# A change to a kernel

A Trainium2 kernel in raw Bass. Each change is traced through the code before it is run; then its result is given, and at the end why.

## The inputs

The reference program's inputs, by name, type and shape:

~~~text
x: float32 [1250, 512]
src: int32 [20000]
dst: int32 [20000]
edge_weight: float32 [20000]
node_vec1: float32 [1250, 1]
L0_gnn_W: float32 [512, 512]
L1_gnn_f_w1: float32 [64, 16]
L1_gnn_f_b1: float32 [16]
L1_gnn_f_w2: float32 [16, 16]
L1_gnn_f_b2: float32 [16]
L1_gnn_s1_w: float32 [4, 16, 512]
L1_gnn_s1_b: float32 [4, 512]
L1_gnn_b1_w: float32 [4, 16, 512]
L1_gnn_b1_b: float32 [4, 512]
L1_gnn_wq: float32 [4, 512, 512]
L1_gnn_bq: float32 [4, 512]
L1_gnn_wk: float32 [4, 512, 512]
L1_gnn_bk: float32 [4, 512]
L1_gnn_wv: float32 [4, 512, 512]
L1_gnn_bv: float32 [4, 512]
L1_gnn_wo: float32 [4, 512, 512]
L1_gnn_bo: float32 [4, 512]
L1_gnn_s2_w: float32 [4, 16, 512]
L1_gnn_s2_b: float32 [4, 512]
L1_gnn_b2_w: float32 [4, 16, 512]
L1_gnn_b2_b: float32 [4, 512]
L1_gnn_m_w1: float32 [4, 512, 512]
L1_gnn_m_b1: float32 [4, 512]
L1_gnn_m_w2: float32 [4, 512, 512]
L1_gnn_m_b2: float32 [4, 512]
L2_gnn_eps: float32 [1]
L2_gnn_W1: float32 [512, 512]
L2_gnn_b1: float32 [512]
L2_gnn_gamma1: float32 [512]
L2_gnn_beta1: float32 [512]
L2_gnn_W2: float32 [512, 512]
L2_gnn_b2: float32 [512]
L2_gnn_gamma2: float32 [512]
L2_gnn_beta2: float32 [512]
L3_gnn_Ws: float32 [8, 512, 64]
L3_gnn_Wb: float32 [8, 64]
L3_gnn_a_w: float32 [8, 128]
L3_gnn_a_b: float32 [8]
~~~

## The kernel

This version passes the check below. Parts that the changes do not touch are left out, as marked.

~~~python
from contextlib import ExitStack
import numpy as np
import concourse.bass as bass
from concourse import mybir
ALU = mybir.AluOpType
ACT = mybir.ActivationFunctionType
AX = mybir.AxisListType
F32 = mybir.dt.float32
F32R = mybir.dt.float32r
BF16 = mybir.dt.bfloat16
F16 = mybir.dt.float16
I32 = mybir.dt.int32
NODES, DIM, EDGES = 1250, 512, 20000
TILE = 125
TILES = NODES // TILE
# ... lines 16 to 22 left out
CHUNKS = DIM // 128
# ... lines 24 to 27 left out
LAYERS1, HEADS1, HDIM1 = 4, 4, 128
# ... lines 29 to 32 left out
def packer(nc, start):
    at = [start]
    def place(name, shape, dtype):
        size = int(np.prod(shape[1:])) * (2 if dtype in (BF16, F16) else 4)
        t = nc.alloc_sbuf_tensor_at(name, shape, dtype, offset=SBUF_BASE + at[0])
        at[0] += -(-size // 32) * 32
        return t
    return place
def edge_layer(nc, fx, psum, src, dst, weight, count_rows, x, log_rows, w0, noise, f_w1, f_b1, f_w2, f_b2, bq, bk, b1):
    with ExitStack() as ctx:
        def sem(name):
            return ctx.enter_context(nc.semaphore(name))
# ... lines 45 to 57 left out
        kept = packer(nc, CONDS_AT + 5024)("counts_by_target_rows", [128, 2, NODES], F32)
# ... lines 59 to 69 left out
        place = packer(nc, VALUES_AT + 5248)
# ... lines 71 to 73 left out
        w_sb = [place(f"first_weight_{c}", [128, DIM], F32) for c in range(2)]
# ... lines 75 to 81 left out
        w_sb.append(place("first_weight_2", [128, DIM], F32))
        w_sb.append(packer(nc, CONDS_AT + 5024 + 10016)("first_weight_3", [128, DIM], F32))
        place = packer(nc, WORK_AT + TILES * DIM * 4)
        phase = place("noise_phase", [2 * FREQS, NODES], F32)
        turns = place("noise_turns", [2 * FREQS, NODES], F32)
        inner = packer(nc, WORK_AT + TILES * DIM * 4)("condition_inner", [COND, NODES], F32)
        absent = packer(nc, WORK_AT + TILES * DIM * 4 + 5024)("absent_counts", [128, TILES, 128], F32)
# ... lines 89 to 146 left out
        def _(sp):
# ... lines 148 to 156 left out
            sp.dma_start(phase[:, :], noise.rearrange("n a -> a n").broadcast_to([2 * FREQS, NODES])).then_inc(n_loaded, 16)
# ... lines 158 to 168 left out
            for q in range(GROUPS0):
                sp.wait_ge(unturn, 3 * q + 3)
                sp.dma_start(count_rows[q * 128:(q + 1) * 128, :], kept[:, q % 2, :]).then_inc(fx.counts_kept[q % 2], 16)
# ... lines 172 to 193 left out
        def _(dve):
# ... lines 195 to 293 left out
            def log_group(q):
# ... lines 295 to 299 left out
                dve.scalar_tensor_tensor(counts, counts, HDIM1 ** 0.5, absent[0:TILE], ALU.mult, ALU.add).then_inc(log_ready, 1)
            begin = load(dve, 0, 0)
            for b in range(BANDS):
                end, skew = load(dve, 1, b), load(dve, 2, b)
                with dve.Fori(begin, end) as n:
# ... lines 305 to 308 left out
                    for k in range(SETS):
                        dve.wait_ge(oh_free, n * SETS + (k + 1))
                        if k == 0:
                            v.tensor_tensor(plain, ids[0:TILE, b * BAND:(b + 1) * BAND].unsqueeze(1).broadcast_to([TILE, SETS, BAND]),
                                            cols[0:TILE, 1, bass.ds(t, SETS)].unsqueeze(2).broadcast_to([TILE, SETS, BAND]),
# ... lines 314 to 316 left out
                        if k == 0:
                            dve.wait_ge(band_half, n + 1)
                            v.tensor_tensor(
                                station[0:TILE, bass.ds(at, 1), :, 1:SPAN, :].rearrange("p a q k j -> p (a q) k j"),
                                plain.unsqueeze(2).broadcast_to([TILE, SETS, 3, BAND]),
                                parts[0:TILE, bass.ds(t, SETS), :].unsqueeze(3).broadcast_to([TILE, SETS, 3, BAND]),
# ... lines 323 to 453 left out
        def _(act):
            act.wait_ge(consts, 3)
            for k in range(SETS):
                nc.scalar.activation(kept[0:1, 0, k:k + 1], ones[0:1, 0:1], ACT.Copy).then_inc(oh_free, 1)
            act.wait_ge(ready, 1)
            def copy_unit(q, u):
# ... lines 460 to 463 left out
                nc.scalar.activation(kept[:, q % 2, 4 * u * TILE:4 * u * TILE + n], TURN_BANK[:, 0:n], ACT.Copy).then_inc(unturn, 1)
# ... lines 465 to 512 left out
SLOT_B_AT = SLOT_A_AT + 4 * 5024
VALUES_AT = SLOT_B_AT + 4 * 5024
WORK_AT = VALUES_AT + TILES * DIM * 4
WORK_SIZE = 33280
HEADW_AT = WORK_AT + WORK_SIZE
CONDS_AT = HEADW_AT + 8192
FIXED_AT = CONDS_AT + 5024 + 4096 + 4096 + 4096
LAST_AT = WORK_AT + TILES * DIM * 4 + 640
ROW_TAIL = 2 * CHUNKS * DIM * 4
PI = float(np.pi)
SPLIT_ROWS, LOW_ROWS = 48, 32
UNIT3 = HDIM1 ** 0.5
BEND3 = 0.8 * UNIT3
class LastWeights:
    def __init__(self, nc):
        place = packer(nc, WORK_AT + TILES * DIM * 4)
        self.bias_a = place("score_bias_row", [128, HEADS3], F32)
        place = packer(nc, LAST_AT)
        self.w_sb = place("projection_weights", [128, CHUNKS, DIM], F32)
        self.row_b = place("projection_bias_row", [128, DIM], F32)
        self.score_w = place("score_weights", [128, CHUNKS, SPLIT_ROWS], F32)
        self.score_b = place("score_biases", [128, SPLIT_ROWS], F32)
        self.score_rows = packer(nc, HEADW_AT + TILES * DIM * 4)("score_vector_rows", [128, 2, DIM], F32)
        self.logs = packer(nc, SLOT_A_AT)("logs_by_source", [128, TILES, NODES], F32)
        self.mask = packer(nc, HEADW_AT)("absent_edges_by_target", [128, TILES, NODES], BF16)
class Fixed:
    def __init__(self, nc):
        place = packer(nc, FIXED_AT)
        self.passed = nc.alloc_semaphore("waits_passed")
        self.counts_kept = [nc.alloc_semaphore(f"counts_kept_{k}") for k in range(2)]
        self.logs_kept = nc.alloc_semaphore("logs_kept")
        self.ident = place("identity", [128, 128], F32)
        self.ones = place("all_ones", [128, 128], F32)
        self.eps = place("norm_eps", [128, 1], F32)
        self.tiny = place("log_floor", [128, 1], F32)
        self.stats = place("norm_stats", [128, 2, 6], F32)
        self.moments = place("norm_moments", [128, 2, 2], F32)
        self.std = place("norm_std", [128, 2], F32)
        self.rstd = place("norm_rstd", [128, 2], F32)
        self.shift = place("norm_shift", [128, 2], F32)
        self.qkb = place("head_biases", [128, 3, LAYERS1 * HEADS1], F32)
        self.peak = place("row_peaks", [128, 2, 2], F32)
        self.mass = place("row_masses", [128, TILES, 3], F32)
        self.nodes = packer(nc, WORK_AT)("nodes", [128, TILES, DIM], F32)
        self.count_src = packer(nc, LOGS_AT)("counts", [128, TILES, WIDE], F32)
        self.count_dst = packer(nc, LOGS_AT)("counts_by_target", [128, TILES, WIDE], F32)
        self.before = packer(nc, HEADW_AT)("layer_input", [128, TILES, DIM], F32)
        self.weight_src = packer(nc, TURNED_AT)("weights", [128, TILES, WIDE], F32)
        self.cond = packer(nc, CONDS_AT)("condition_parts", [96, NODES], F32R)
        place = packer(nc, VALUES_AT + 2 * CHUNKS * DIM * 4 + 2944)
        self.factor = place("diagonal_factor", [128, 2], F32)
        self.diagonal = place("diagonal", [128, TILE], F32)
ROW_PARTS = ((0, 112), (112, TILE))
def wait_apart(eng, fx, sem, value):
    eng.wait_ge(sem, value)
    eng.sem_inc(fx.passed, 1)
def norm_stats(dve, fx, at, rows, own, own_value, var_ready):
    dve.bn_stats(fx.stats[0:TILE, at, :], rows).then_inc(own, 1)
    wait_apart(dve, fx, own, own_value)
    dve.bn_aggr(fx.moments[0:TILE, at, :], fx.stats[0:TILE, at, :]).then_inc(var_ready, 1)
def norm_std(nc, fx, at, std_ready):
    nc.scalar.activation(fx.std[0:TILE, at:at + 1], fx.moments[0:TILE, at, 1:2], ACT.Sqrt,
                         bias=fx.eps[0:TILE, :]).then_inc(std_ready, 1)
def norm_rows(dve, fx, at, out, rows, own, own_value):
    dve.reciprocal(fx.rstd[0:TILE, at:at + 1], fx.std[0:TILE, at:at + 1]).then_inc(own, 1)
    dve.wait_ge(own, own_value)
    return dve.tensor_scalar(out, rows, fx.moments[0:TILE, at, 0:1], fx.rstd[0:TILE, at:at + 1],
                             ALU.subtract, ALU.mult)
def three(pe, out, left, right, first, last):
    (lh, ll), (rh, rl) = left, right
    pe.matmul(out, lh, rh, start=first, stop=False, skip_group_check=True)
    pe.matmul(out, lh, rl, start=False, stop=False, skip_group_check=True)
    return pe.matmul(out, ll, rh, start=False, stop=last, skip_group_check=True)
def second_layer(nc, fx, psum, spill, count_rows, next_eps, wq, wk, wv, wo, m1, m2, bv, bo, b2, s1, sb1, t1, tb1, s2, sb2, t2, tb2):
    with ExitStack() as ctx:
        def sem(name):
            return ctx.enter_context(nc.semaphore(name))
        EARLY = 4
        place = packer(nc, TURNED_AT)
        y_h = place("turned_high", [128, CHUNKS, NODES], F32R)
        y_l = place("turned_low", [128, CHUNKS, NODES], F32R)
        slot_weights, slot_row, attended, other_first, queries, keys = [], [], [], [], [], []
        for q, at in (("a", SLOT_A_AT), ("b", SLOT_B_AT)):
            place = packer(nc, at)
            slot_weights.append([place(f"slot_{q}_{p}", [128, CHUNKS, DIM], F32R) for p in ("high", "low")])
            slot_row.append(place(f"slot_{q}_bias_row", [128, DIM], F32))
            place = packer(nc, at)
            attended.append(place(f"attended_turned_{q}", [128, HEADS1 - 1, NODES], F32))
            other_first.append([place(f"other_first_keys_{q}_{p}", [128, CUTS[0][1]], F32R) for p in ("high", "low")])
            place = packer(nc, at)
            queries.append([place(f"queries_{q}_{p}", [128, NODES], F32R) for p in ("high", "low")])
            keys.append([[place(f"keys_{q}_{k}_{p}", [128, z - a], F32R) for p in ("high", "low")] for k, (a, z) in enumerate(CUTS)])
# ... lines 605 to 610 stand in the diff
        vf = place("value_rows", [128, 2, DIM], F32)
        place = packer(nc, WORK_AT)
        prob = place("probabilities", [128, 2, NODES], F32)
        pt = place("turned_probability_parts", [128, 2, 2 * TILES, 128], BF16)
        place = packer(nc, WORK_AT + TILES * DIM * 4)
        parts = place("probability_parts", [128, 2, 2 * TILES, 128], BF16)
        other_last = [place(f"other_last_keys_{p}", [128, NODES - CUTS[2][0]], F32R) for p in ("high", "low")]
        early = packer(nc, HEADW_AT)("early_rows", [128, EARLY, DIM], F32)
        hw = packer(nc, HEADW_AT)("head_weights", [128, 2, 2, CHUNKS, HDIM1], F32R)
        place = packer(nc, CONDS_AT + 5024)
        sw = place("condition_weight_parts", [96, 2, DIM], F32R)
        raw = place("condition_weights", [32, 2, DIM], F32)
        stage = place("weight_stage", [128, 2, DIM], F32)
        pair_y = (y_h, y_l)
        def sem(name):
            return ctx.enter_context(nc.semaphore("L1_" + name))
        raw_loaded = sem("raw_loaded")
        conds_ready = sem("conds_ready")
        cond_own = sem("cond_own")
        stage_w0 = sem("stage_w0")
        stage_w1 = sem("stage_w1")
        split_high = sem("split_high")
# ... lines 633 to 639 stand in the diff
        var_ready = sem("var_ready")
        std_ready = sem("std_ready")
        finish_own = sem("finish_own")
        rstd_own = sem("rstd_own")
        y_ready = sem("y_ready")
        y_turned = sem("y_turned")
        y_high = sem("y_high")
        y_low = sem("y_low")
        v_prod = sem("v_prod")
        v_copied = sem("v_copied")
        v_sum = sem("v_sum")
        v_high = sem("v_high")
        v_low = sem("v_low")
        proj_prod = sem("proj_prod")
        proj_high = sem("proj_high")
        proj_low = sem("proj_low")
        qk_done = sem("qk_done")
        scored = sem("scored")
        peaked = sem("peaked")
        exped = sem("exped")
        inverted = sem("inverted")
        parts_clear = sem("probability_parts_clear")
        part_high = sem("probability_high")
        part_low = sem("probability_low")
        high_turned = [sem(f"high_turned_{k}") for k in range(2)]
        low_turned = [sem(f"low_turned_{k}") for k in range(2)]
        pv_done = sem("pv_done")
        o_done = sem("o_done")
        att_high = sem("att_high")
        att_low = sem("att_low")
        o_prod = sem("o_prod")
        x_biased = sem("x_biased")
        residual = sem("residual")
        h_prod = sem("h_prod")
        h_rows = sem("h_rows")
        h_high = sem("h_high")
        h_low = sem("h_low")
        m_prod = sem("m_prod")
        x_done = sem("x_done")
        x2_biased = sem("x2_biased")
        counts_loaded = sem("counts_loaded")
        eps_loaded = sem("next_eps_loaded")
        diagonal_own = sem("diagonal_step")
        stage_loaded = [stage_w0, stage_w1]
        GROUPS = TILES // 2
        FIRST_PROJECTIONS = ((0, 0), (1, 0), (0, 1), (1, 1), (1, 2), (0, 2))
        PROJECTIONS = ((1, 0), (0, 0), (1, 2), (0, 1), (1, 1), (0, 2))
        NEXT_AT = {3: 0, 5: 1, 6: 2, 8: 3, 9: 4}
        CUT_TILES = (5, 9, TILES)
        STEPS, LAG, DRAIN = TILES * HEADS1, 3, 2
        AFTER = TILES + 2
        HIDDEN_AT = {5: (0,), 6: (1,), 7: (2,), 8: (3,), 9: (4,), 10: (5,), 11: (6, 7), 12: (8,), 13: (9,)}
# ... lines 692 to 697 stand in the diff
            return (b + 1) % 2
        def attended_slot(b):
            return b % 2
        def output_bank(t):
            return bank(3 + t) if t < 3 else bank(3 if t % 2 else 7)
        def cols(t):
            return slice(t * TILE, (t + 1) * TILE)
        def norm_at(bp, s):
            if bp >= 0 and 0 <= s < TILES:
                return bp, 1, s
            if bp < LAYERS1 - 1 and 0 <= s - AFTER < TILES:
                return bp + 1, 0, s - AFTER
            return None
        def steps_of(bp, more):
            return range(DRAIN if bp >= 0 else AFTER, AFTER + TILES + (more if bp < LAYERS1 - 1 else 0))
        def kept_rows(t):
            return early[0:TILE, t, :] if t < EARLY else fx.nodes[0:TILE, t, :]
        def score_bank(h, i):
            return 3 * ((h + i) % 2)
        def projection_bank(h, c):
            if h == 0:
                return (3, 7)[c % 2]
            return score_bank(h, 1) if c == 4 else 7
        def projection_of(h, c):
            return (FIRST_PROJECTIONS if h == 0 else PROJECTIONS)[c]
        def keys_of(b, h, cut):
            if h % 2 == 1 and cut != 1:
                return other_first[attended_slot(b)] if cut == 0 else other_last
            return keys[scored_slot(b)][cut]
        def projected(b, h, c, part):
            w, cut = projection_of(h, c)
            return queries[scored_slot(b)][part][:, CUTS[cut][0]:CUTS[cut][1]] if w == 0 else keys_of(b, h, cut)[part][:, :]
        def projection_at(h, i):
            if i == 0 and h > 0:
                return h, 5
            return (h + 1, NEXT_AT[i]) if h < HEADS1 - 1 and i in NEXT_AT else None
        def weighted_bank(h, i):
            return 6 + i % 2 if h == HEADS1 - 1 else 6
        def by_tile(rows):
            return rows.rearrange("p (d n) -> p d n", n=TILE)
        def row_scores(dve, scores, i, T, scale):
            p = fx.peak[0:TILE, T % 2]
            dve.tensor_tensor_reduce(prob[0:TILE, T % 2, :], scores, fx.count_src[0:TILE, i, 0:NODES], scale, MASKED,
                                     ALU.add, ALU.max, p[:, 0:1]).then_inc(scored, 1)
            dve.wait_ge(scored, T + 1)
            dve.tensor_scalar(p[:, 1:2], p[:, 0:1], MASKED * 1e-5, -1.0, ALU.max, ALU.mult).then_inc(peaked, 1)
        def row_mass(dve, i, T):
            m = fx.mass[0:TILE, i]
            dve.wait_ge(exped, T + 1)
            dve.tensor_scalar(m[:, 1:2], m[:, 0:1], 1e-30, None, ALU.max).then_inc(inverted, 1)
            dve.wait_ge(inverted, 2 * T + 1)
            dve.reciprocal(m[:, 2:3], m[:, 1:2]).then_inc(inverted, 1)
        block = ctx.enter_context(nc.Block())
        @block.sync
        def _(sp):
            def weight(b, i, src):
                sp.wait_ge(w_ready, 24 * b + i + 1)
                sp.dma_start(stage[:, i % 2, :] if len(src.shape) == 2 else
                             stage[:, i % 2, :].rearrange("p (c n) -> p c n", c=CHUNKS), src).then_inc(stage_loaded[i % 2], 16)
            def rows_of(w, b, c):
                return w[b:b + 1, c * 128:(c + 1) * 128, :].rearrange("a p n -> (a p) n")
            def head_of(w, b, h):
                return w[b:b + 1, :, h * HDIM1:(h + 1) * HDIM1].rearrange("a (c p) n -> p (a c) n", p=128)
            def condition(b, mats, ph):
                if b > 0 or ph == 1:
                    sp.wait_ge(conds_ready, 2 * b + ph)
                for k, (w, bias) in enumerate(mats):
                    sp.dma_start(raw[0:COND, k, :], w[b:b + 1].rearrange("a c n -> (a c) n")).then_inc(raw_loaded, 16)
                    sp.dma_start(raw[COND:COND + 1, k, :], bias[b:b + 1, :]).then_inc(raw_loaded, 16)
            def bias_row(out, v, b, n):
# ... lines 768 to 773 stand in the diff
                    sp.wait_ge(scored, 40 * LAYERS1)
                    sp.wait_ge(fx.logs_kept, 32)
                by_tile = count_rows[0:NODES, :].rearrange("(t p) s -> p t s", p=TILE)
                for a, z in ROW_PARTS:
                    sp.dma_start(fx.count_dst[a:z, t0:t1_, 0:NODES], by_tile[a:z, t0:t1_]).then_inc(counts_loaded, 16)
            def block_inputs(b):
                condition(b, ((s1, sb1), (t1, tb1)), 0)
                for i in (0, 1):
                    weight(b, i, rows_of(wv, b, i))
                if b > 0:
                    sp.wait_ge(x2_biased, 10 * b)
                bias_row(slot_row[attended_slot(b)], bv, b, 3 * b)
                for i in (2, 3):
                    weight(b, i, rows_of(wv, b, i))
                for i in range(4):
                    weight(b, 4 + i, head_of((wk, wq)[i % 2], b, i // 2))
                for t0, t1_ in SPILLS:
                    sp.wait_ge(x_done, 10 * b + t1_)
                    for a, z in ROW_PARTS:
                        sp.dma_start(spill[b].rearrange("(t p) d -> p t d", p=TILE)[a:z, t0:t1_], fx.nodes[a:z, t0:t1_]).then_inc(x_spilled, 16)
            sp.wait_ge(w_ready, 2)
            for k in range(2):
                sp.wait_ge(fx.counts_kept[k], 8 * GROUPS0)
            block_inputs(0)
            for b in range(LAYERS1):
                kept = spill[b].rearrange("(t p) d -> p t d", p=TILE)
                for h in range(HEADS1):
                    for i in range(TILES):
                        T = 40 * b + 10 * h + i
                        sp.wait_ge(part_high, T + 1)
                        if T >= 2:
                            sp.wait_ge(pv_done, T - 1)
                        sp.dma_start_transpose(pt[:, T % 2, 0:TILES], parts[:, T % 2, 0:TILES].rearrange("p d n -> p (d n)")).then_inc(high_turned[T % 2], 16)
                        sp.wait_ge(part_low, T + 1)
                        sp.dma_start_transpose(pt[:, T % 2, TILES:], parts[:, T % 2, TILES:].rearrange("p d n -> p (d n)")).then_inc(low_turned[T % 2], 16)
                        if h < HEADS1 - 2 and i in (5, 8):
                            k = 8 + 2 * h + (i == 8)
                            weight(b, k, head_of((wk, wq)[k % 2], b, h + 2))
                        if h == HEADS1 - 2 and i in (5, 8):
# ... lines 813 to 830 stand in the diff
                for k, t in enumerate(range(EARLY, TILES, 2)):
                    for a, z in ROW_PARTS:
                        sp.dma_start(fx.nodes[a:z, t:t + 2], kept[a:z, t:t + 2]).then_inc(x_back[k], 16)
                if b == LAYERS1 - 1:
                    sp.dma_start(fx.factor[:, 0:1], next_eps.rearrange("(a b) -> a b", a=1).broadcast_to([128, 1])).then_inc(eps_loaded, 16)
                    target_counts(0)
                for i in (2, 3):
                    weight(b, 16 + i, rows_of(m1, b, i))
                for i in (0, 1):
                    weight(b, 20 + i, rows_of(m2, b, i))
                if b == LAYERS1 - 1:
                    target_counts(1)
                    target_counts(2)
                for i in (2, 3):
                    weight(b, 20 + i, rows_of(m2, b, i))
                if b < LAYERS1 - 1:
                    block_inputs(b + 1)
            sp.wait_ge(mod_ready, 20 * LAYERS1)
            sp.wait_ge(conds_ready, 2 * LAYERS1)
            first = spill[0].rearrange("(t p) d -> p t d", p=TILE)
            for k, (t0, t1_) in enumerate(SPILLS):
                for a, z in ROW_PARTS:
                    sp.dma_start(fx.before[a:z, t0:t1_], first[a:z, t0:t1_]).then_inc(x_back[k], 16)
            for k in range(len(SPILLS)):
                sp.wait_ge(x_back[k], 32 * LAYERS1 + 32)
            sp.wait_ge(counts_loaded, 32 * len(COUNT_PIECES))
        @block.gpsimd
        def _(pool):
            def split(b, i, high, low):
                st = stage[:, i % 2, :]
                wait_apart(pool, fx, stage_loaded[i % 2], 16 * (12 * b + i // 2 + 1))
                if len(high.shape) == 3:
                    st = st.rearrange("p (c n) -> p c n", c=CHUNKS)
                nc.gpsimd.tensor_copy(high, st).then_inc(split_high, 1)
                pool.wait_ge(split_high, 24 * b + i + 1)
                nc.gpsimd.tensor_tensor(low, st, high.bitcast(F32), ALU.subtract).then_inc(w_ready, 1)
            def condition(b, ph):
                if ph == 1:
                    wait_apart(pool, fx, raw_loaded, 64 * (2 * b + ph + 1))
                    nc.gpsimd.tensor_copy(sw[64:96], raw[:, :, :]).then_inc(cond_own, 1)
                    wait_apart(pool, fx, cond_own, 4 * b + 2 * ph + 1)
                    nc.gpsimd.tensor_copy(sw[0:32], raw[:, :, :]).then_inc(cond_own, 1)
                pool.wait_ge(cond_own, 4 * b + 2 * ph + 2)
                nc.gpsimd.tensor_tensor(sw[32:64], raw[:, :, :], sw[0:32].bitcast(F32), ALU.subtract).then_inc(conds_ready, 1)
                pool.wait_ge(conds_ready, 2 * b + ph + 1)
            for k in range(2):
                pool.wait_ge(fx.counts_kept[k], 8 * GROUPS0)
            pool.memset(raw[:, :, :], 0.0).then_inc(w_ready, 1)
            pool.wait_ge(w_ready, 1)
# ... lines 880 to 913 stand in the diff
                    for i in range(4):
                        split(b, 20 + i, second[0][:, i, :], second[1][:, i, :])
                    for t in range(7, TILES):
                        with_second_bias(t)
                b = bp + 1
                if b < LAYERS1:
                    value_weights = slot_weights[attended_slot(b)]
                    if b > 0:
                        pool.wait_ge(x2_biased, 10 * b)
                    condition(b, 0)
                    if b > 0:
                        pool.wait_ge(h_prod, 10 * b)
                    for i in range(4):
                        split(b, i, value_weights[0][:, i, :], value_weights[1][:, i, :])
                    if b > 0:
                        pool.wait_ge(residual, 10 * b)
                    for i in (0, 1):
                        split(b, 4 + i, hw[:, 0, 1 - i], hw[:, 1, 1 - i])
                    pool.wait_ge(bias_loaded, 48 * b + 16)
                    for i in range(TILES + 1):
                        if i < TILES:
                            pool.wait_ge(v_copied, 10 * b + i + 1)
                            nc.gpsimd.tensor_tensor(vf[0:TILE, i % 2, :], vf[0:TILE, i % 2, :], slot_row[attended_slot(b)][0:TILE, :],
                                                    ALU.add).then_inc(v_sum, 1)
                        if i >= 1:
                            t = i - 1
                            pool.wait_ge(v_high, 10 * b + t + 1)
                            nc.gpsimd.tensor_tensor(v_l[0:TILE, t, :], vf[0:TILE, t % 2, :], v_h[0:TILE, t, :],
                                                    ALU.subtract).then_inc(v_low, 1)
            for b in range(LAYERS1):
                between(b - 1)
                pool.wait_ge(v_low, 10 * b + 10)
                if b == 0:
                    pool.memset(parts[96:128], 0.0).then_inc(parts_clear, 1)
                    pool.wait_ge(parts_clear, 1)
                pool.memset(parts[:, :, :, TILE:128], 0.0).then_inc(parts_clear, 1)
                pool.wait_ge(parts_clear, b + 2)
                for h in range(HEADS1 - 1):
                    if h == 1:
                        pool.wait_ge(mod_ready, 20 * b + 10)
                        pool.wait_ge(w_ready, 24 * b + 2 + 8)
                        condition(b, 1)
                    for k in range(2):
                        i = 6 + 2 * h + k
                        pool.wait_ge(proj_prod, 24 * b + 6 * h + (5 + k if h > 0 else 6))
                        split(b, i, hw[:, 0, 1 - k], hw[:, 1, 1 - k])
                high, low = slot_weights[attended_slot(b)]
# ... lines 961 to 966 stand in the diff
        @block.tensor
        def _(pe):
            def modulation(b, ph, t):
                L = 20 * b + 10 * ph + t
                pe.wait_ge(conds_ready, 2 * b + ph + 1)
                if L >= 1:
                    pe.wait_ge(y_ready, L)
                for k in range(2):
                    mm = pe.matmul(bank(k)[0:TILE], fx.cond[:, cols(t)], sw[:, k, :], start=True, stop=True)
                mm.then_inc(mod_ready, 1)
            def turn_rows(b, ph, t):
                L = 20 * b + 10 * ph + t
                pe.wait_ge(y_ready, L + 1)
                if ph == 1 and t == 1:
                    pe.wait_ge(o_done, 40 * b + 39)
                if L >= 2:
                    pe.wait_ge(y_low, L - 1)
                for c in range(CHUNKS):
                    mm = pe.transpose(bank(4 * (t % 2) + 2)[:, c * TILE:(c + 1) * TILE], yr[0:TILE, t % 2, c * 128:(c + 1) * 128],
                                      fx.ident[0:TILE, 0:TILE])
                mm.then_inc(y_turned, 1)
            def rows_product(t, out, weights, split=None, attended=None):
                for c in range(CHUNKS):
                    if split is not None:
                        pe.wait_ge(w_ready, split + c + 1)
                    if attended is not None:
                        pe.wait_ge(att_low, attended + c + 1 + (t if c == CHUNKS - 1 else 0))
                    mm = three(pe, out[0:TILE], [p[:, c, cols(t)] for p in pair_y], [p[:, c, :] for p in weights],
                               c == 0, c == CHUNKS - 1)
                return mm
            def hidden_half(b, k):
                n, half = k // 2, k % 2
                if k == 0:
                    pe.wait_ge(w_ready, 24 * b + 20 + 2)
                if half == 0:
                    pe.wait_ge(y_low, 20 * b + 10 + 2 * n + 2)
                if n >= 1:
                    pe.wait_ge(h_rows, 20 * b + 4 * n - 2 + 2 * half)
                for j in (2 * half, 2 * half + 1):
                    for c in range(CHUNKS):
                        mm = three(pe, bank(4 + half)[:, 256 * (j % 2):256 * (j % 2) + 250],
                                   [p[:, c, j * 128:(j + 1) * 128] for p in slot_weights[scored_slot(b)]],
                                   [p[:, c, 250 * n:250 * n + 250] for p in pair_y], c == 0 and j % 2 == 0, c == CHUNKS - 1)
                mm.then_inc(h_prod, 1)
            def output_rows(b, t):
                if t == 0:
                    pe.wait_ge(scored, 40 * b + 39)
                elif t == 4:
                    pe.wait_ge(o_done, 40 * b + 40)
                elif t >= 3:
                    pe.wait_ge(residual, 10 * b + t - 1)
                rows_product(t, output_bank(t), slot_weights[attended_slot(b)], 24 * b + 12 + 2 if t == 0 else None, 13 * b).then_inc(o_prod, 1)
            def second_rows(b, t):
                pe.wait_ge(h_low, 5 * b + t // 2 + 1)
                if t == 0:
                    pe.wait_ge(w_ready, 24 * b + 24 + 2)
                pe.wait_ge(*((residual, 10 * b + 10) if t < 2 else (x_done, 10 * b + 10 + t - 1)))
                rows_product(t, bank(4 * (t % 2) + 3), slot_weights[attended_slot(b)]).then_inc(m_prod, 1)
            def value_rows(b, t):
                pe.wait_ge(y_low, 20 * b + t + 1)
                if t >= 2:
                    pe.wait_ge(v_copied, 10 * b + t - 1)
                elif b > 0:
                    pe.wait_ge(h_rows, 20 * b)
                rows_product(t, bank(4 + t % 2), slot_weights[attended_slot(b)], 24 * b + 2 if t == 0 else None).then_inc(v_prod, 1)
            def project(b, h, c):
                w, cut = projection_of(h, c)
                a, z = CUTS[cut]
                if h == 0:
                    if c == 0:
                        pe.wait_ge(w_ready, 24 * b + 6 + 2)
                    pe.wait_ge(y_low, 20 * b + CUT_TILES[cut])
                    pe.wait_ge(*((x_done, 10 * b + 9 + c) if c < 2 else (proj_low, 24 * b + c - 1)))
                else:
                    if c < 2:
                        pe.wait_ge(w_ready, 24 * b + 6 + 2 * h + 1 + c)
                    if c == 4:
                        pe.wait_ge(scored, 40 * b + 10 * h - 1)
                    else:
                        pe.wait_ge(proj_low, 24 * b + 6 * h + min(c, 4))
# ... lines 1047 to 1049 left out
                mm.then_inc(proj_prod, 1)
# ... lines 1051 to 1070 left out
            for b in range(LAYERS1):
                between(b - 1)
                def scores(h, i):
# ... lines 1074 to 1085 left out
                    mm.then_inc(qk_done, 1)
                def weighted(h, i):
# ... lines 1088 to 1090 left out
                    if h == HEADS1 - 1 and i > 0:
# ... lines 1092 to 1095 left out
                    for d in range(TILES):
                        mm = three(pe, bank(weighted_bank(h, i))[:, 0:TILE], [p[0:TILE, d, h * HDIM1:(h + 1) * HDIM1] for p in (v_h, v_l)],
                                   [pt[0:TILE, T % 2, k * TILES + d, 0:TILE] for k in range(2)], d == 0, d == TILES - 1)
                    mm.then_inc(pv_done, 1)
                pe.wait_ge(proj_low, 24 * b + 6)
                pe.wait_ge(v_copied, 10 * b + 10)
                for h in range(HEADS1):
# ... lines 1103 to 1110 left out
                weighted(HEADS1 - 1, TILES - 3)
                pe.wait_ge(scored, 40 * b + 40)
                between_step(b, 0)
                weighted(HEADS1 - 1, TILES - 2)
                between_step(b, 1)
                weighted(HEADS1 - 1, TILES - 1)
            between(LAYERS1 - 1)
        @block.scalar
        def _(act):
# ... lines 1120 to 1133 left out
            def projected_high(b, h, c):
                w, cut = projection_of(h, c)
                wait_apart(act, fx, proj_prod, 24 * b + 6 * h + c + 1)
                nc.scalar.activation(projected(b, h, c, 0), bank(projection_bank(h, c))[:, 0:CUTS[cut][1] - CUTS[cut][0]], ACT.Identity,
                                     bias=fx.qkb[:, w, HEADS1 * b + h:HEADS1 * b + h + 1]).then_inc(proj_high, 1)
# ... lines 1139 to 1182 left out
            for b in range(LAYERS1):
                between(b - 1)
                act.wait_ge(v_low, 10 * b + 10)
                act.wait_ge(x_spilled, 96 * b + 96)
                def attended_high(c):
                    act.wait_ge(proj_prod, 24 * b + 24)
                    act.wait_ge(o_done, 40 * b + 10 * c + 10)
                    nc.scalar.activation(y_h[:, c, :], attended[attended_slot(b)][:, c, :], ACT.Copy).then_inc(att_high, 1)
# ... lines 1191 to 1203 left out
                def attend(h, i):
                    T = 40 * b + 10 * h + i
                    act.wait_ge(pv_done, T + 1)
                    if h < HEADS1 - 1:
                        nc.scalar.activation(attended[attended_slot(b)][:, h, cols(i)], bank(weighted_bank(h, i))[:, 0:TILE], ACT.Copy).then_inc(o_done, 1)
# ... lines 1209 to 1211 left out
                for h in range(HEADS1):
                    more = h < HEADS1 - 1
                    for i in range(TILES):
# ... lines 1215 to 1227 left out
                        if not more and i < HEADS1 - 1:
                            attended_high(i)
                attend(HEADS1 - 1, TILES - 3)
                attend(HEADS1 - 1, TILES - 2)
                between_step(b, 0)
                attend(HEADS1 - 1, TILES - 1)
# ... lines 1234 to 1236 left out
        def _(dve):
# ... lines 1238 to 1265 left out
            def projected_low(b, h, c):
                w, cut = projection_of(h, c)
                dve.wait_ge(proj_high, 24 * b + 6 * h + c + 1)
                dve.scalar_tensor_tensor(projected(b, h, c, 1), bank(projection_bank(h, c))[:, 0:CUTS[cut][1] - CUTS[cut][0]],
                                         fx.qkb[:, w, HEADS1 * b + h:HEADS1 * b + h + 1], projected(b, h, c, 0).bitcast(F32),
                                         ALU.add, ALU.subtract).then_inc(proj_low, 1)
            def joined(t):
# ... lines 1273 to 1280 left out
                for k, (t0, _) in enumerate(SPILLS):
                    if t == t0:
                        dve.wait_ge(x_back[k], 32 * LAYERS1 + 32)
# ... lines 1284 to 1298 left out
            def between_step(bp, s):
                if norm_at(bp, s - 2):
                    finish(*norm_at(bp, s - 2))
                if bp >= 0 and s < TILES:
                    dve.wait_ge(o_prod, 10 * bp + s + 1)
                    dve.wait_ge(x_biased, 10 * bp + s + 1)
                    if s < EARLY:
                        dve.wait_ge(part_low, 40 * bp + 40)
                    dve.tensor_tensor(fx.nodes[0:TILE, s, :], output_bank(s)[0:TILE], kept_rows(s),
# ... lines 1308 to 1339 left out
            for b in range(LAYERS1):
                between(b - 1)
                dve.wait_ge(x_spilled, 96 * b + 96)
                dve.wait_ge(v_low, 10 * b + 10)
                def attended_low(c):
                    dve.wait_ge(att_high, 13 * b + c + 1)
                    dve.tensor_tensor(y_l[:, c, :], attended[attended_slot(b)][:, c, :], y_h[:, c, :].bitcast(F32),
                                      ALU.subtract).then_inc(att_low, 1)
                def last_attended_low(i):
                    T = 40 * b + 10 * (HEADS1 - 1) + i
                    dve.wait_ge(att_high, 13 * b + HEADS1 + i)
                    dve.tensor_tensor(y_l[:, HEADS1 - 1, cols(i)], bank(weighted_bank(HEADS1 - 1, i))[:, 0:TILE], y_h[:, HEADS1 - 1, cols(i)].bitcast(F32),
                                      ALU.subtract).then_inc(att_low, 1)
                    dve.wait_ge(att_low, 13 * b + HEADS1 + i)
# ... lines 1354 to 1362 left out
                for h in range(HEADS1):
                    more = h < HEADS1 - 1
                    for i in range(TILES):
# ... lines 1366 to 1373 left out
                        wait_apart(dve, fx, qk_done, T + 1)
# ... lines 1375 to 1377 left out
                        row_scores(dve, psum[0:TILE, at:at + NODES], i, T, HDIM1 ** -0.5)
# ... lines 1379 to 1382 left out
                        if not more and 1 <= i <= HEADS1 - 1:
# ... lines 1384 to 1395 left out
def third_layer(nc, fx, lw, psum, count_rows, log_rows, w1, b1, g1, be1, w2, b2, g2, be2, ws, wb, a_w, a_b):
    with ExitStack() as ctx:
        def sem(name):
            return ctx.enter_context(nc.semaphore("L2_" + name))
# ... lines 1400 to 1402 left out
        place = packer(nc, VALUES_AT)
        w = [place(f"batch_weight_{k}", [128, CHUNKS, DIM], F32) for k in range(2)]
# ... lines 1405 to 1408 left out
        weighted = place("score_vector_products", [128, DIM], F32)
# ... lines 1410 to 1422 left out
        def _(sp):
# ... lines 1424 to 1431 left out
            sp.dma_start(lw.row_b[:, :], wb.rearrange("(a h) d -> a (h d)", a=1).broadcast_to([128, DIM])).then_inc(last_loaded, 16)
            sp.dma_start(lw.bias_a[:, :], a_b.rearrange("(a h) -> a h", a=1).broadcast_to([128, HEADS3])).then_inc(last_loaded, 16)
            for k in range(2):
                sp.dma_start(lw.score_rows[:, k, :].rearrange("p (h d) -> p h d", h=HEADS3),
                             a_w[:, k * HDIM3:(k + 1) * HDIM3].unsqueeze(0).broadcast_to([128, HEADS3, HDIM3])).then_inc(last_loaded, 16)
            early, by_tile = TILES - 2, log_rows.rearrange("(t p) s -> p t s", p=TILE)
            for a, z in ROW_PARTS:
                sp.dma_start(lw.logs[a:z, 0:early, :], by_tile[a:z, 0:early, :]).then_inc(logs_loaded, 16)
# ... lines 1440 to 1445 left out
            for a, z in ROW_PARTS:
                sp.dma_start(lw.logs[a:z, early:, :], by_tile[a:z, early:, :]).then_inc(logs_loaded, 16)
# ... lines 1448 to 1562 left out
def fourth_layer(nc, fx, lw, psum, out):
    with ExitStack() as ctx:
        def sem(name):
            return ctx.enter_context(nc.semaphore("L3_" + name))
# ... lines 1567 to 1643 left out
        def _(dve):
            high, low = fx.ident[0:SPLIT_ROWS, 0:WAYS], fx.ident[0:SPLIT_ROWS, LOW_ROWS:SPLIT_ROWS]
            dve.tensor_tensor(fold[:, :], high, low, ALU.add).then_inc(picked, 1)
            dve.tensor_copy(row_pick[:, :, :], fx.ident[0:TILES, 0:TILES].unsqueeze(2).broadcast_to([TILES, TILES, 128])).then_inc(picked, 1)
            dve.wait_ge(picked, 2)
            dve.tensor_copy(pick[:, :, :], fold[:, :].bitcast(F32).unsqueeze(2).broadcast_to([SPLIT_ROWS, WAYS, 128])).then_inc(picked, 1)
# ... lines 1650 to 1686 left out
            def out_part(h, k):
# ... lines 1688 to 1696 left out
                dve.tensor_tensor(part[0:TILE, k], view[:, :, 0:HDIM3], v.unsqueeze(2).broadcast_to([TILE, HALF, HDIM3]),
# ... lines 1698 to 1891 left out
def graph_network(nc, t, out):
# ... lines 1893 to 1895 left out
    spill = nc.dram_tensor("block_inputs_kept", [LAYERS1, NODES, DIM], F32, kind="Internal").ap()
    count_rows = nc.dram_tensor("counts_kept", [WIDE, NODES], F32, kind="Internal").ap()
    log_rows = nc.dram_tensor("logs_kept", [NODES, NODES], F32, kind="Internal").ap()
# ... lines 1899 to 1904 left out
    second_layer(nc, fx, psum, spill, count_rows, l2("eps"), l1("wq"), l1("wk"), l1("wv"), l1("wo"), l1("m_w1"), l1("m_w2"), l1("bv"), l1("bo"),
# ... lines 1906 to 1909 left out
def kernel(**inputs):
# ... lines 1911 to 1920 left out
    out = nc.dram_tensor("out_nodes", (NODES, DIM), _mybir.dt.float32, kind="ExternalOutput").ap()
# ... lines 1922 to 1924 left out
~~~

## The check

Each version is built for the chip and then run in the instruction-level simulator with its race detector on. The run must end, and the outputs must be finite and agree with the reference within bounds. A version can fail by a data race, a semaphore race, a deadlock, NaN or inf, wrong values, a read of memory that it has not written, or a refusal by the build. The simulator fills memory that was never written with NaN and refuses most reads of bytes that still belong to an earlier tile.

## Change 1, to the kernel above

~~~diff
--- before.py
+++ after.py
@@ -605,6 +605,7 @@
         place = packer(nc, VALUES_AT)
         v_h = place("values_high", [128, TILES, DIM], BF16)
         v_l = place("values_low", [128, TILES, DIM], BF16)
+        out_bias = packer(nc, VALUES_AT + TILES * DIM * 2)("output_bias_row", [128, HEADS1, 2 * HDIM1], F32)
         hidden = packer(nc, VALUES_AT)("hidden_rows", [128, 2, CHUNKS, 250], F32)
         place = packer(nc, WORK_AT + TILES * DIM * 4)
         yr = place("conditioned_rows", [128, 2, DIM], F32)
@@ -633,7 +634,7 @@
         w_ready = sem("w_ready")
         bias_loaded = sem("bias_row_loaded")
         x_spilled = sem("x_spilled")
-        x_early = sem("x_early")
+        x_early = [sem(f"x_early_{k}") for k in range(EARLY)]
         x_back = [sem(f"x_back_{k}") for k in range((TILES - EARLY) // 2)]
         mod_ready = sem("mod_ready")
         stats_own = sem("stats_own")
@@ -692,6 +693,7 @@
         PROJECT_AT = {AFTER + TILES: (0,), AFTER + TILES + 1: (1,), AFTER + TILES + 2: (2,), AFTER + TILES + 3: (3, 4, 5)}
         SPILLS = ((0, 4), (4, 8), (8, TILES))
         COUNT_PIECES = ((0, 2), (2, 6), (6, TILES))
+        EARLY_AT = {1: 0, 2: 1, 6: 2, 7: 3}
         def bank(n):
             return psum[:, n * BANK:(n + 1) * BANK]
         def scored_slot(b):
@@ -768,6 +770,9 @@
                 if n > 0:
                     sp.wait_ge(bias_loaded, 16 * n)
                 sp.dma_start(out[:, :], v[b:b + 1, :].broadcast_to([128, DIM])).then_inc(bias_loaded, 16)
+            def output_bias(b):
+                sp.wait_ge(bias_loaded, 16 * (3 * b + 1))
+                sp.dma_start(out_bias[:, :, 0:HDIM1], bo[b:b + 1, :].broadcast_to([128, DIM]).rearrange("p (c n) -> p c n", c=HEADS1)).then_inc(bias_loaded, 16)
             def target_counts(k):
                 t0, t1_ = COUNT_PIECES[k]
                 if k == 0:
@@ -813,18 +818,20 @@
                             weight(b, 12 + (i == 8), rows_of(wo, b, int(i == 8)))
                         if h == HEADS1 - 1 and i in (3, 5):
                             weight(b, 14 + (i == 5), rows_of(wo, b, 2 + (i == 5)))
-                        if h == HEADS1 - 1 and i == 7:
+                        if h == HEADS1 - 1 and i == 8:
                             weight(b, 16, rows_of(m1, b, 0))
-                        if h == HEADS1 - 1 and i == 8:
-                            sp.wait_ge(qk_done, 40 * b + 40)
-                            bias_row(slot_row[attended_slot(b)], bo, b, 3 * b + 1)
+                        if h == HEADS1 - 1 and i == 4:
+                            sp.wait_ge(pv_done, 40 * b + 10 * (HEADS1 - 1))
+                            output_bias(b)
                         if h == 0 and i == 2:
                             condition(b, ((s2, sb2), (t2, tb2)), 1)
-                        if h == HEADS1 - 1 and i == 3:
-                            sp.wait_ge(proj_prod, 24 * b + 24)
-                            sp.wait_ge(x_spilled, 96 * b + 96)
+                        if h == HEADS1 - 1 and i in EARLY_AT:
+                            t = EARLY_AT[i]
+                            if t == 0:
+                                sp.wait_ge(proj_prod, 24 * b + 24)
+                                sp.wait_ge(x_spilled, 96 * b + 96)
                             for a, z in ROW_PARTS:
-                                sp.dma_start(early[a:z], kept[a:z, 0:EARLY]).then_inc(x_early, 16)
+                                sp.dma_start(early[a:z, t:t + 1], kept[a:z, t:t + 1]).then_inc(x_early[t], 16)
                 weight(b, 17, rows_of(m1, b, 1))
                 bias_row(slot_row[scored_slot(b)], b2, b, 3 * b + 2)
                 sp.wait_ge(pv_done, 40 * b + 40)
@@ -880,34 +887,33 @@
             pool.affine_select(out=raw[:, 0, :], in_=raw[:, 0, :], compare_op=ALU.not_equal, fill=1.0,
                                base=-(COND + 1), pattern=[[0, DIM]], channel_multiplier=1).then_inc(w_ready, 1)
             pool.wait_ge(w_ready, 2)
+            def with_output_bias(b, t):
+                if t == 0:
+                    pool.wait_ge(bias_loaded, 48 * b + 32)
+                if t < EARLY:
+                    pool.wait_ge(x_early[t], 32 * b + 32)
+                if t >= EARLY and t % 2 == 0:
+                    pool.wait_ge(x_back[(t - EARLY) // 2], 32 * b + 32)
+                kept = kept_rows(t).rearrange("p (c n) -> p c n", c=HEADS1)
+                nc.gpsimd.tensor_tensor(kept, kept, out_bias[0:TILE, :, 0:HDIM1], ALU.add).then_inc(x_biased, 1)
             def between(bp):
                 b = bp
                 if b >= 0:
                     first, second = slot_weights[scored_slot(b)], slot_weights[attended_slot(b)]
-                    def with_output_bias(t):
-                        if t == 0:
-                            pool.wait_ge(bias_loaded, 48 * b + 32)
-                            pool.wait_ge(x_early, 32 * b + 32)
-                        if t >= EARLY and t % 2 == 0:
-                            pool.wait_ge(x_back[(t - EARLY) // 2], 32 * b + 32)
-                        kept = kept_rows(t)
-                        nc.gpsimd.tensor_tensor(kept, kept, slot_row[attended_slot(b)][0:TILE, :], ALU.add).then_inc(x_biased, 1)
                     def with_second_bias(t):
                         if t == 0:
                             pool.wait_ge(bias_loaded, 48 * b + 48)
                         pool.wait_ge(y_ready, 20 * b + 10 + t + 1)
                         nc.gpsimd.tensor_tensor(fx.nodes[0:TILE, t, :], fx.nodes[0:TILE, t, :], slot_row[scored_slot(b)][0:TILE, :],
                                                 ALU.add).then_inc(x2_biased, 1)
-                    for t in range(EARLY):
-                        with_output_bias(t)
                     for i in range(2):
                         split(b, 16 + i, first[0][:, i, :], first[1][:, i, :])
                     for t in range(EARLY, 6):
-                        with_output_bias(t)
+                        with_output_bias(b, t)
                     for i in range(2, 4):
                         split(b, 16 + i, first[0][:, i, :], first[1][:, i, :])
                     for t in range(6, TILES):
-                        with_output_bias(t)
+                        with_output_bias(b, t)
                     for t in range(7):
                         with_second_bias(t)
                     pool.wait_ge(o_prod, 10 * b + 10)
@@ -961,6 +967,8 @@
                 pool.wait_ge(att_low, 13 * b + HEADS1 - 1)
                 for i in range(12, 16):
                     if i == 15:
+                        for t in range(EARLY):
+                            with_output_bias(b, t)
                         pool.wait_ge(qk_done, 40 * b + 40)
                     split(b, i, high[:, i - 12, :], low[:, i - 12, :])
             between(LAYERS1 - 1)
~~~

### Trace

1. The hunks, in order.
 - `out_bias` is added: `[128, 4, 256]` F32 at `VALUES_AT + 10240`.
 - `x_early` becomes four semaphores. `EARLY_AT = {1:0, 2:1, 6:2, 7:3}`.
 - `output_bias(b)` loads `bo` into `out_bias[:, :, 0:128]` and increments `bias_loaded`.
 - On SP in head 3, `weight(b,16)` moves from i=7 to i=8. The `bo` load moves from i=8 to i=4, with a `pv_done` wait in place of the `qk_done` wait. The early rows go one tile per trip.
 - `with_output_bias` on Pool is hoisted, and views rows as `[125,4,128]`. Tiles 0..3 now run before split 15.

2. Which bytes does `out_bias` cover? `v_h` takes 10*512*2 = 10240 bytes, so `v_l` starts where `out_bias` starts. `out_bias` row c is 1024 bytes, the same as one `v_l` tile. The DMA writes the first 512 bytes of rows 0..3, which are `v_l` tiles 0..3, columns 0..255 (heads 0 and 1). Head 3 reads `[.., d, 384:512]`, bytes 768..1023 of each tile, and head 2 reads bytes 512..767. No live head shares a byte.

3. Are heads 0 and 1 finished by then? The guard is `sp.wait_ge(pv_done, 40 * b + 10 * (HEADS1 - 1))`, 40b+30, so heads 0..2 are complete. The increment hangs on the last matmul, and the Trainium skill states in its TensorE page that matmuls complete in program order. Pool's writes of `v_l` precede this through `v_low`, for which ACT and DVE wait before the scores. The load is ordered after both.

4. What else lives at 10240..14336 past `VALUES_AT`? `hidden` is 2*4*250*4 = 8000 bytes from 0, clear of it. `fx.factor` is at 16384+2944 = 19328, also clear. Block b+1 rewrites `v_l` from Pool, after Pool's own `wait_ge(residual, 10 * b)` for the new b. Residuals need `x_biased`, so all ten `out_bias` reads are complete. Each tile is rewritten in full on partitions 0:125, and `weighted` reads only those.

5. `bias_loaded` counts: bv brings it to 48b+16. `output_bias` waits for 16*(3b+1) = 48b+16 and brings it to 48b+32. b2 waits for 16*(3b+2) = 48b+32 and brings it to 48b+48. Pool's wait for 48b+32 at t=0 can be met only by the complete bo load, since b2 is issued only once SP has seen 48b+32. Pool's wait for 48b+16 precedes `v_sum`, hence precedes the `pv_done` that SP needs. No two DMAs overlap on this semaphore.

6. The removed `sp.wait_ge(qk_done, 40 * b + 40)` also stood before `bias_row(slot_row[scored_slot(b)], b2, ...)`. Does b2 now overwrite live keys? `slot_row` is at 16384..18432 of the slot. Queries take 2*5024 and the keys follow from 10048, so the row lies on late key parts, which head 3 reads up to its last score. Before b2, SP passes trip h=3, i=9 with `wait_ge(part_high, T + 1)` = 40b+40. Parts for T=40b+39 come after `exped` and `scored`, and DVE scores only after `wait_apart(dve, fx, qk_done, T + 1)`. `weight(b,17)` also waits for `w_ready` 24b+18, which is split 15, and Pool waits for `qk_done` 40b+40 before it. Two chains replace the removed wait.

7. The `bo` destination was `slot_row[attended_slot(b)]`, which shares bytes with `other_first` (from 3*5024 = 15072, used by head 3). That hazard is gone, because nothing writes the row there now. Split 15 writes `low[:,3,:]`, bytes 14336..16384, over `other_first`; its `qk_done` wait is kept between the four bias adds and the split.

8. Early rows: `early` is 4*2048 = 8192 bytes at `HEADW_AT`, exactly `hw`. The first DMA moves from i=3 to i=1. The waits `proj_prod 24b+24` and `x_spilled 96b+96` run at i=1 when t=0, and t=1,2,3 follow on the same issuing queue. Since 24b+24 is the last projection of the block, no `hw` read remains. Each tile receives two DMAs of 16 for parts (0,112),(112,125), so `x_early[t]` gains 32 per block, and Pool waits for 32b+32. For b=0 it is 32; for b=3 it is 128. These are full counts on separate semaphores, and the next block's loads come after this block's residuals.

9. Could SP block at i=1? `projection_at` gives (3,5) at step h=3, i=0. That projection waits for `proj_low`, and PE needs at most the turned probabilities of older T, which SP has issued. At i=1 SP has also issued T=31's transposes already. At i=4, T=40b+34, the trip itself waited for `pv_done` at T-1 = 40b+33, so the new 40b+30 wait is already met.

10. Could Pool and SP wait on each other? Pool order is splits 12, 13, 14, bias adds 0..3, `qk_done` 40b+40, split 15. The adds need bo (i=4) and `x_early[3]` (i=7). SP before i=7 needs `weight(b,15)` at i=5: `w_ready` 24b+16, split 13 complete. Split 14 uses weight 14 from i=3. At i=8 `weight(b,16)` needs 24b+17, split 14, which precedes the adds. `weight(b,17)` needs split 15, and by then SP has issued every load and transpose of the block's trips over h and i. PE needs split 15 only in `output_rows`, placed after the scores. No cycle appears in the printed waits; some PE, ACT and DVE loop lines are left out.

11. `x_biased` still counts t=0..9 in order from one engine: 0..3 early, then 4,5, then 6..9. DVE's wait for 10b+s+1 matches its tile. Its overwrite of `fx.nodes` tiles 0..3 keeps the `part_low 40b+40` guard, which is independent of the earlier adds. Tiles 4..9 still wait for `x_back` at even t.

12. Operand legality: both Pool inputs and the output are SBUF F32 `[125,4,128]`. The DMA is F32 to F32 `[128,4,128]` with a repeating source only and contiguous 512-byte runs, partitions in dim 0. Weight 16 uses stage slot 0 after split 14 released it, and its semaphore order is unchanged. Three further semaphores are a small growth.

13. Weighing: no fault is found. The riskiest new access is the bias DMA into `v_l` while head 3 is still multiplied; it closes by the disjoint columns and by `sp.wait_ge(pv_done, 40 * b + 10 * (HEADS1 - 1))`. What remains is the interleaved byte ranges, if they were judged coarsely, and the unseen lines. The forecast is a pass.

Verdict before the run: it passes the check (chance of passing: 87 in 100).

### Result

The version passed the check. It also gave the right result on a Trainium2 chip.

## Why change 1 passed

A near version failed with a semaphore race:

~~~text
SemaphoreRace: Pool (I-12619) waits for semaphore $150 L1_x_early >= 32, which can be met by SP (I-11489) (incremented it to 32) and also by SP (I-11496) (incremented it to 64): on hardware the wait may pass after either.
~~~

From that version to this one:

~~~diff
--- before.py
+++ after.py
@@ -635,5 +635,5 @@
         bias_loaded = sem("bias_row_loaded")
         x_spilled = sem("x_spilled")
-        x_early = sem("x_early")
+        x_early = [sem(f"x_early_{k}") for k in range(EARLY)]
         x_back = [sem(f"x_back_{k}") for k in range((TILES - EARLY) // 2)]
         mod_ready = sem("mod_ready")
@@ -832,5 +832,5 @@
                                 sp.wait_ge(x_spilled, 96 * b + 96)
                             for a, z in ROW_PARTS:
-                                sp.dma_start(early[a:z, t:t + 1], kept[a:z, t:t + 1]).then_inc(x_early, 16)
+                                sp.dma_start(early[a:z, t:t + 1], kept[a:z, t:t + 1]).then_inc(x_early[t], 16)
                 weight(b, 17, rows_of(m1, b, 1))
                 bias_row(slot_row[scored_slot(b)], b2, b, 3 * b + 2)
@@ -892,5 +892,5 @@
                     pool.wait_ge(bias_loaded, 48 * b + 32)
                 if t < EARLY:
-                    pool.wait_ge(x_early, 128 * b + 32 * (t + 1))
+                    pool.wait_ge(x_early[t], 32 * b + 32)
                 if t >= EARLY and t % 2 == 0:
                     pool.wait_ge(x_back[(t - EARLY) // 2], 32 * b + 32)
~~~

The place that could most easily break is the early-row reload. Each block now issues eight DMAs, two per tile, on four separate trips, and Pool adds the bias tile by tile.

In the near version all eight incremented one `x_early`, and Pool waited for `128 * b + 32 * (t + 1)`. The message says its `>= 32` wait can be met by I-11489 (to 32) and also by I-11496 (to 64), likely the second DMAs of tiles 0 and 1. The rule is stated on the Trainium skill's DMA page: a DMA's increments arrive per engine, DMAs are not completed in issue order, and two in flight on one semaphore can fill each other's count. So 32 need not mean that tile 0 has landed.

Here `then_inc(x_early[t], 16)` gives each tile its own semaphore. A block adds exactly 2 * 16 = 32 to it, and `pool.wait_ge(x_early[t], 32 * b + 32)` asks for all of it, so both parts must be complete in either order. The next block's load of tile t comes only after this block's wait has been used.

The bias load over `v_l` holds separately: head 3 reads bytes 768..1023 of each 1024-byte tile, the DMA writes bytes 0..511 of tiles 0..3, and `pv_done` 40b+30 has retired heads 0 to 2.

The trace in hindsight. The forecast was right. Step 8 decided it: it counts 32 per tile per block and notes "full counts on separate semaphores", though step 13 ranks the bias DMA as the riskier access.

Step 7 is false twice. "`other_first` (from 3*5024 = 15072": `attended` is one tensor of 3*1250*4 = 15000 bytes, padded to 15008, so `other_first` starts at 15008. "nothing writes the row there now": `bias_row(slot_row[attended_slot(b)], bv, b, 3 * b)` still writes it at block start; only the `bo` load left.

Steps 9 and 10 rested partly on left-out PE, ACT and DVE loops; the completed run settles the deadlock doubt for this version. It also settles step 13's doubt about coarsely judged byte ranges.

To carry over. When one load is cut into pieces that are consumed one by one, check that every increment which a wait does not count is ordered after that wait or after the increments that it counts. A semaphore per piece, waited on for its full count, gives that here; a partial count over DMAs still in flight does not.
